# A change to a kernel

A Trainium2 kernel in raw Bass for eight cores. Each change is traced through the code before it is run; then its result is given, and at the end why.

## The inputs

From the reference program:

~~~python
kernel_name = 'mk_xattn_ffn_d2_seqx_r8_2c94a7'
~~~

The reference program's inputs, by name, type and shape, before any split over the cores:

~~~text
x: float32 [32, 128, 128]
ctx_1024: float32 [32, 128, 128]
L0_xattn_Wq: float32 [128, 128]
L0_xattn_bq: float32 [128]
L0_xattn_Wk: float32 [128, 128]
L0_xattn_bk: float32 [128]
L0_xattn_Wv: float32 [128, 128]
L0_xattn_bv: float32 [128]
L0_xattn_Wo: float32 [128, 128]
L0_xattn_bo: float32 [128]
L0_ffn_clip_x: float32 [1]
L0_ffn_clip_down: float32 [1]
L0_ffn_w_gate: float32 [352, 128]
L0_ffn_w_up: float32 [352, 128]
L0_ffn_w_down: float32 [128, 352]
L1_xattn_Wq: float32 [128, 128]
L1_xattn_Wk: float32 [128, 128]
L1_xattn_Wv: float32 [128, 128]
L1_xattn_bv: float32 [128]
L1_xattn_Wo: float32 [128, 128]
L1_xattn_bo: float32 [128]
L1_ffn_gate_w: float32 [16, 128]
L1_ffn_expert_bias: float32 [16]
L1_ffn_w1: float32 [16, 128, 128]
L1_ffn_w2: float32 [16, 128, 128]
L1_ffn_w3: float32 [16, 128, 128]
L1_ffn_sw1: float32 [128, 128]
L1_ffn_sw2: float32 [128, 128]
L1_ffn_sw3: float32 [128, 128]
~~~

## The kernel

This version passes the check below. Parts that the changes do not touch are left out, as marked.

~~~python
from contextlib import ExitStack, contextmanager
import concourse.bass as bass
from concourse import mybir
F32 = mybir.dt.float32
F16 = mybir.dt.float16
BF16 = mybir.dt.bfloat16
ALU = mybir.AluOpType
ACT = mybir.ActivationFunctionType
AX = mybir.AxisListType
P = 128
B = 32
S = 128
D = 128
H = 16
DK = D // H
HG = 4
NG = H // HG
CB = 4
CT = CB * S
NC = B // CB
CORES = 8
OWN = NC // CORES
OB = B // CORES
# ... lines 24 to 27 left out
E = 16
TOPK = 4
R = HG * DK
MROW = 3 * R
# ... lines 32 to 37 left out
EPS = 1e-5
# ... lines 39 to 41 left out
BIG = 1e30
LOSCALE = 2048.0
# ... lines 44 to 51 left out
def build(nc, x, ctxT, w, consts, outT):
    ds = bass.ds
    with ExitStack() as top:
        def sb(name, shape, dt=F32):
            return top.enter_context(nc.sbuf_tensor(name, shape, dt))
        def sem(name):
            return top.enter_context(nc.semaphore(name))
        X = sb("X", [P, B, D])
        XOWN = sb("XOWN", [P, OB, D])
        STATS = sb("STATS", [P, 2, B, 6])
        MV0, MV1 = sb("MV0", [P, B, 2]), sb("MV1", [P, B, 2])
        CMX = sb("CMX", [P, NC])
        MEAN = sb("MEAN", [P, OB])
        RSTD = sb("RSTD", [P, OB])
        VAR, NWS = sb("VAR", [P, OB]), sb("NWS", [P, OB])
        CONST = sb("CONST", [P, 3, CB])
        packed = sb("packed", [P, PACKED])
        identf = packed[:, 0:P]
# ... lines 70 to 78 left out
        onesf = sb("onesf", [P, P])
# ... lines 80 to 82 left out
        HL = sb("HL", [P, 2, 4, CT], F16)
# ... lines 84 to 89 left out
        HOWN = sb("HOWN", [P, NI, CT])
        EXPERTS = E + 1
        n_w = EXPERTS * D
        w_hi, w_lo = (sb(f"experts_{part}", [P, 3 * n_w], F16) for part in ("hi", "lo"))
        SEL = sb("SEL", [P, E, P], F16)
        GW = sb("GW", [P, E])
        EB = sb("EB", [P, E])
        sel_col = sb("sel_col", [P, E])
        PS = top.enter_context(nc.psum_tensor("PS", [P, 8 * 512], F32))
        bank = [PS[:, n * 512:(n + 1) * 512] for n in range(8)]
        def chunk_root(dve, moments, b, step):
            nc.vector.tensor_copy(MEAN[:, :], moments[:, b:b + CB, 0])
            nc.vector.tensor_scalar(VAR[:, :], moments[:, b:b + CB, 1], EPS, None, ALU.add).then_inc(step, 1)
            dve.wait_ge(step, 2)
            nc.vector.tensor_tensor(NWS[:, :], RSTD[:, :], RSTD[:, :], ALU.mult).then_inc(step, 1)
            dve.wait_ge(step, 3)
            nc.vector.scalar_tensor_tensor(NWS[:, :], NWS[:, :], -0.5, VAR[:, :], ALU.mult, ALU.mult).then_inc(step, 1)
# ... lines 107 to 112 stand in the diff
        q_hi, q_lo, k_hi, k_lo = range(4)
        RING_V = 3
        V_SLOT1 = NC % RING_V
        def k_stores(scratch, u):
            rows = scratch.rearrange("(m n d) t -> m d n t", n=3, d=DK)
            return [(rows[:, :, n, :], HL[:, u, part, :]) for n, part in ((0, k_hi), (2, k_hi), (1, k_lo))]
        def q_stores(scratch, u):
            rows = scratch.rearrange("(m n d) t -> m d n t", n=3, d=DK)
            return [(rows[:, :, n, :], HL[:, u, part, :]) for n, part in ((0, q_hi), (1, q_hi), (2, q_lo))]
        def k_loads(scratch, u):
            return [(KP[u][0:MROW, :, :], scratch.rearrange("(g r) t -> r g t", g=NG))]
        def q_loads(scratch, u):
            rows = scratch.rearrange("(g h r) t -> h r g t", g=NG, h=HG)
            step = MROW // HG
            return [(QD[u][step * h:step * (h + 1), :, h, :], rows[h]) for h in range(HG)]
        K_PIECE, V_PIECE, XT_PIECE, Q_PIECE = range(4)
# ... lines 129 to 135 stand in the diff
            nb = B if first else OB
            chunks = nb // CB
            TL = 3 if first else OB
            if first:
                PIECES = [(4 * c + p - (5 if c else 9), c, p) for c in range(chunks) for p in range(4)]
                PIECES += [(4 * chunks + p - 5, chunks, p) for p in (K_PIECE, V_PIECE)]
            else:
                PIECES = []
            order = {(c, p): n for n, (_, c, p) in enumerate(PIECES)}
# ... lines 145 to 154 left out
            LAST = nb + TL + 3
# ... lines 156 to 167 left out
            with ExitStack() as own:
                def osb(name, shape, dt=F32):
                    return own.enter_context(nc.sbuf_tensor(f"{name}{L}", shape, dt))
                XN = osb("XN", [P, 2, CB, D])
# ... lines 172 to 211 left out
                with nc.Block() as block:
# ... lines 213 to 290 left out
                    def _(pool):
                        count = [0]
                        def link(ins):
                            count[0] += 1
                            ins.then_inc(pstep, 1)
                            pool.wait_ge(pstep, count[0])
                        def normalise(which, moments, aggregated, c, out, done):
                            b = slice(c * CB, (c + 1) * CB)
                            full = [P, CB, D]
                            var, mean = moments[:, b, 1], moments[:, b, 0]
                            v, r = NWT[:, which, 0, :], NWT[:, which, 1, :]
                            pool.wait_ge(aggregated, (c + 1) * CB)
                            link(nc.gpsimd.tensor_tensor(v, var, CONST[:, 0, :], ALU.add))
                            link(nc.gpsimd.tensor_tensor(r, v, CONST[:, 1, :], ALU.pow))
                            link(nc.gpsimd.tensor_tensor(v, v, r, ALU.mult))
                            link(nc.gpsimd.tensor_tensor(v, v, r, ALU.mult))
                            link(nc.gpsimd.tensor_tensor(v, v, CONST[:, 1, :], ALU.mult))
                            link(nc.gpsimd.tensor_tensor(v, v, CONST[:, 2, :], ALU.add))
                            link(nc.gpsimd.tensor_tensor(r, r, v, ALU.mult))
                            link(nc.gpsimd.tensor_tensor(out, X[:, b, :], mean.unsqueeze(2).to_broadcast(full), ALU.subtract))
                            nc.gpsimd.tensor_tensor(out, out, r.unsqueeze(2).to_broadcast(full), ALU.mult).then_inc(done, 1)
# ... lines 312 to 325 left out
                        def split_weights(n):
                            a, b = (("w1", "sw1"), ("w3", "sw3"), ("w2", "sw2"))[n]
                            hi, lo = (part[:, n * n_w:(n + 1) * n_w] for part in (w_hi, w_lo))
# ... lines 329 to 332 left out
                        def load_weights(n):
# ... lines 334 to 336 left out
                            raw = w_raw[:, :].rearrange("p (e i) -> p e i", i=D)
                            pool.dma_start(raw[:, 0:E, :], w[a]).then_inc(w_in, 16)
                            pool.dma_start(raw[:, E, :], w[b]).then_inc(w_in, 16)
                        if first:
# ... lines 341 to 354 left out
                                    if s == 7 + 8 * n:
                                        split_weights(n)
                            own_power(pool, last_root)
# ... lines 358 to 363 stand in the diff
                            n = order[c, p]
                            u = q_slot(c)
                            out = piece_bank(c, p)
                            if not first or n >= 4 and (c, p) != (1, V_PIECE):
                                wait(pe, kept, n)
                                wait(pe, low, sum(order[cp] < n for cp in LOWS))
                            if first and (c, p) == (1, V_PIECE):
                                pe.wait_ge(kept, order[0, XT_PIECE] + 1)
# ... lines 372 to 375 left out
                            weights = 1 if not first or c == chunks else 0
# ... lines 377 to 387 left out
                        def scores(b, half):
                            c = b // CB
                            u, tok = q_slot(c), slice(b % CB * S, (b % CB + 1) * S)
                            at = max_bank(b, half)
# ... lines 392 to 486 left out
                        for s in range(START, LAST):
# ... lines 488 to 490 left out
                            if first and 0 <= s < TL:
                                warm(WARM_FILL)
                            if not first and alive(s):
                                warm(WARM_STEP)
                            if alive(t_):
# ... lines 496 to 501 stand in the diff
                                turn_maxima(s - 1)
                            if alive(o):
                                product_v(o)
# ... lines 505 to 508 left out
                            if first and 0 <= s < TL:
                                warm(WARM_FILL)
# ... lines 511 to 514 left out
                            if first and s == LAST - 1:
                                pe.wait_ge(maxed, 2 * nb)
# ... lines 517 to 521 left out
                            if alive(t_):
                                scores_T(t_, 3)
                            if alive(o - 1):
# ... lines 525 to 530 stand in the diff
                            u = q_slot(c)
                            weights = 1 if not first or c == chunks else 0
                            act.wait_ge(piece_mm, order[c, p] + 1)
                            src = piece_bank(c, p)
                            if p == XT_PIECE:
                                ins = nc.scalar.copy(XNT[:, u, :], src)
                            if p in (K_PIECE, Q_PIECE):
                                part, bias = (k_hi, 1) if p == K_PIECE else (q_hi, 0)
                                if first and c >= 2:
                                    if p == K_PIECE:
                                        act.wait_ge(stored_k[u], 48 * (c // 2))
                                        act.wait_ge(spread, c - 1)
# ... lines 543 to 617 left out
                    def _(dve):
# ... lines 619 to 625 left out
                        def make_low(c, p):
                            weights = 1 if not first or c == chunks else 0
                            u = q_slot(c)
                            part, bias = (k_hi, 1) if p == K_PIECE else (q_hi, 0)
                            dve.wait_ge(kept, order[c, p] + 1)
                            nc.vector.scalar_tensor_tensor(HL[:, u, part + 1, :], piece_bank(c, p), bqk[:, weights, bias:bias + 1],
                                                           HL[:, u, part, :], ALU.add, ALU.subtract).then_inc(low, 1)
# ... lines 633 to 641 left out
                        def normalise(b):
                            dve.wait_ge(turned, b + 1)
                            wait(dve, of_turned, b - 1)
                            out = bank[6][:, 0:2 * S].rearrange("p (h v) -> p h v", v=HV)
                            nc.vector.reciprocal(REC[:, b % 2, :].unsqueeze(2), out[:, :, DK:DK + 1]).then_inc(recd, 1)
                            dve.wait_ge(recd, b + 1)
                            nc.vector.tensor_tensor(OQ[:, b % 2, :].rearrange("p (h d) -> p h d", d=DK), out[:, :, 0:DK],
                                                    REC[:, b % 2, :].unsqueeze(2).to_broadcast([P, H, DK]),
                                                    ALU.mult).then_inc(normed, 1)
# ... lines 651 to 690 left out
                        for s in range(START, LAST):
# ... lines 692 to 694 left out
                            if s == (START + OB if first else nb):
                                wait(dve, maxed, 0 if first else 2 * nb)
                                nc.vector.memset(bank[4][:, 0:2 * S], 0.0).then_inc(otz, 1)
# ... lines 698 to 709 left out
                            for b in stats_step.get(s, []):
                                moments_in(b)
                                if b == OB - 1:
                                    dve.wait_ge(agg0, OB)
# ... lines 714 to 719 stand in the diff
                            for c, p in at_step.get(s, []):
                                if (c, p) in low_order:
                                    make_low(c, p)
# ... lines 723 to 728 left out
                        if first:
# ... lines 730 to 735 left out
                            dve.wait_ge(agg1, nb)
# ... lines 737 to 761 left out
        ones_set, padded, made = sem("ones_set"), sem("short_tiles_padded"), sem("bias_operands_made")
# ... lines 763 to 777 left out
        def prepare_vector(dve):
            nc.vector.memset(CONST[:, 0, :], EPS)
            nc.vector.memset(CONST[:, 1, :], -0.5)
            nc.vector.memset(CONST[:, 2, :], 1.5)
            nc.vector.memset(onesf[:, :], 1.0).then_inc(const_made, 1)
            nc.vector.memset(WR[ROWS[-1]:P, NI - 1:2 * NI:NI, :], 0.0).then_inc(padded, 1)
        def prepare_biases(dve):
            dve.wait_ge(packed_in, 16 * len(packed_loads))
# ... lines 786 to 794 stand in the diff
                ins = nc.vector.tensor_scalar(BVW[:, L, :], identf, 0.0, bvc[:, L:L + 1], ALU.mult, ALU.add)
            ins.then_inc(made, 1)
        def prepare_pool(pool, root):
# ... lines 798 to 805 left out
            pool.wait_ge(root, 2)
            nc.gpsimd.memset(KP[1][MROW:MROW + 1, :, :], MSCALE).then_inc(rows_set[1], 1)
            pool.wait_ge(rows_set[1], 1)
        def ffn_weights_vector(dve):
            count = [0]
            def link(ins):
                count[0] += 1
                ins.then_inc(chain, 1)
# ... lines 814 to 835 left out
            def round_down():
                link(nc.vector.tensor_scalar(WDR[:, :], WDR[:, :], ISW[:, 2 * NI:], MAGIC, ALU.mult, ALU.add))
            def clip_tiles():
                linked()
                nc.vector.tensor_scalar(WR[:, :, :], WR[:, :, :], MAGIC, QMAX, ALU.subtract, ALU.min).then_inc(quantised, 1)
            def clip_down():
                nc.vector.tensor_scalar(WDR[:, :], WDR[:, :], MAGIC, QMAX, ALU.subtract, ALU.min).then_inc(quantised, 1)
# ... lines 843 to 856 stand in the diff
                link(nc.vector.tensor_scalar(SIG[:, :], SIG[:, :], 1.0, None, ALU.add))
            def sigmoid():
                linked()
                link(nc.vector.reciprocal(SIG[:, :], SIG[:, :]))
            return [largest, largest_down, scales, inverses, round_tiles(0), round_tiles(1), round_down, clip_tiles,
                    clip_down, diagonal, select_columns, select(0), select(1), sigmoid_sum, sigmoid]
        def ffn_weights_tensor(pe):
# ... lines 864 to 871 left out
            nc.tensor.matmul(bank[5][:, D:2 * D], onesf[:, :], sd_diag[:, :], start=True, stop=True).then_inc(w_turned, 1)
# ... lines 873 to 879 left out
        def ffn():
            LAST_TILE = NI - 1
            TURN, MUL = 1, 2
            RING = 4
            up_bank = bank[2:2 + RING]
            with ExitStack() as own:
                def osb(name, shape, dt=F32):
                    return own.enter_context(nc.sbuf_tensor(name, shape, dt))
# ... lines 888 to 901 left out
                turned, xq = sem("x_turned"), sem("x_integers")
                gate_mm, up_mm, silu = sem("gate_mm"), sem("up_mm"), sem("silu_done")
                hid, hid_last, up_kept = sem("hidden_made"), sem("hidden_last_made"), sem("up_last_kept")
# ... lines 905 to 927 left out
                with nc.Block() as block:
# ... lines 929 to 931 left out
                        def link(ins):
                            count[0] += 1
                            ins.then_inc(step, 1)
                            dve.wait_ge(step, count[0])
# ... lines 936 to 1047 left out
                        def gate_up(*which):
                            def stage(n):
                                for i in which:
                                    m, rows = n * NI + i, ROWS[i]
                                    if i == 0:
                                        pe.wait_ge(xq, n + 1)
                                    if m >= 2:
                                        pe.wait_ge(silu, m - 1)
                                    nc.tensor.matmul(bank[m % 2][0:rows, :], WGT[:, 0, P * i:P * i + rows], XQ[:, n % 2, :],
                                                     start=True, stop=True).then_inc(gate_mm, 1)
                                    up_read(pe, m - RING)
                                    nc.tensor.matmul(up_bank[m % RING][0:rows, :], WGT[:, 1, P * i:P * i + rows],
                                                     XQ[:, n % 2, :], start=True, stop=True).then_inc(up_mm, 1)
                            return stage
# ... lines 1062 to 1077 left out
                    def _(act):
                        def round_input(n):
                            if n >= 2:
                                act.wait_ge(turned, n - 1)
                            xn = XOWN[:, :, :] if n < OWN else X[:, n * CB:(n + 1) * CB, :]
# ... lines 1083 to 1088 left out
                        def gate_silu(*which):
                            def stage(n):
                                for i in which:
# ... lines 1092 to 1096 left out
                                    if i == LAST_TILE:
                                        act.wait_ge(up_mm, m + 1)
                                        product_done(act, m - 2 * NI)
                                        nc.scalar.copy(UL[0:rows, n % 2, :], up_bank[m % RING][0:rows, :]).then_inc(up_kept, 1)
# ... lines 1101 to 1108 left out
                        nc.scalar.activation(HQ[:, 1, :], HOWN[:, 1, :], ACT.Copy, bias=-MAGIC).then_inc(h_ints, 1)
        W1, W3, W2 = ([part[:, n * n_w:(n + 1) * n_w].rearrange("p (e i) -> p e i", i=D) for part in (w_hi, w_lo)]
                      for n in range(3))
        def moe():
# ... lines 1113 to 1137 stand in the diff
                HH, HL = (osb(n, [P, SLOTS, TOK], F16) for n in ("HH", "HLE"))
                YT = osb("YT", [P, TOK])
                xn, turned, x_kept, x_hi, x_lo = (sem(f"m_{n}") for n in ("normed", "turned", "xt_kept", "x_hi", "x_lo"))
                logits, chain, ex = sem("m_logits"), sem("router_chain"), sem("router_exp")
# ... lines 1142 to 1217 stand in the diff
                            down_mm(j)
                    @block.scalar
                    def _(act):
                        def make_silu(j):
                            act.wait_ge(gate_mm, j + 1)
                            if j >= 2:
# ... lines 1224 to 1259 stand in the diff
                            make_low(nc.gpsimd, j).then_inc(hid_lo, 1)
                    @block.vector
                    def _(dve):
                        count = [0]
                        def link(ins):
                            count[0] += 1
                            ins.then_inc(chain, 1)
                            dve.wait_ge(chain, count[0])
                        def make_product(j):
                            dve.wait_ge(up_mm, j + 1)
                            dve.wait_ge(silu, j + 1)
                            if j >= RING:
                                dve.wait_ge(hid, j - RING + 1)
                            nc.vector.tensor_tensor(HU[:, j % RING, :], bank[2 + j % 2][:, :], SL[:, j % 2, :],
                                                    ALU.mult).then_inc(product, 1)
                        def gate(j):
# ... lines 1276 to 1301 stand in the diff
                        link(nc.vector.memset(T8[:, :, TOPK:], -BIG))
# ... lines 1303 to 1341 stand in the diff
        ffn()
        layer(1)
        moe()
def kernel(**inputs):
# ... lines 1346 to 1351 left out
    hidden = i[:, None] <= i[None, :]
    hidden[0, 0] = False
# ... lines 1354 to 1373 left out
    for core in range(CORES):
# ... lines 1375 to 1382 left out
    outT = nc.dram_tensor("outT", (D, OB * S), F32, kind="ExternalOutput").ap()
# ... lines 1384 to 1388 left out
~~~

## The check

Each version is built for the chip and then run in the instruction-level simulator with its race detector on. The run must end, and the outputs must be finite and agree with the reference within bounds. A version can fail by a data race, a semaphore race, a deadlock, NaN or inf, wrong values, a read of memory that it has not written, or a refusal by the build. The simulator fills memory that was never written with NaN and refuses most reads of bytes that still belong to an earlier tile.

## Change 1, to the kernel above

~~~diff
--- before.py
+++ after.py
@@ -107,6 +107,24 @@
             dve.wait_ge(step, 4)
             nc.vector.scalar_tensor_tensor(RSTD[:, :], NWS[:, :], 1.5, RSTD[:, :], ALU.add, ALU.mult).then_inc(step, 1)
             dve.wait_ge(step, 5)
+        def begin_root(moments, b, batches, step):
+            nc.vector.tensor_copy(MEAN[:, batches], moments[:, b + batches.start:b + batches.stop, 0])
+            nc.vector.tensor_scalar(VAR[:, batches], moments[:, b + batches.start:b + batches.stop, 1], EPS, None,
+                                    ALU.add).then_inc(step, 1)
+        def part_power(pool, batches, step):
+            pool.wait_ge(step, 1)
+            nc.gpsimd.tensor_tensor(RSTD[:, batches], VAR[:, batches], CONST[:, 1, batches], ALU.pow).then_inc(step, 1)
+        def finish_root(dve, batches, step):
+            r, v, n = RSTD[:, batches], VAR[:, batches], NWS[:, batches]
+            dve.wait_ge(step, 2)
+            nc.vector.tensor_tensor(n, r, r, ALU.mult).then_inc(step, 1)
+            dve.wait_ge(step, 3)
+            nc.vector.scalar_tensor_tensor(n, n, -0.5, v, ALU.mult, ALU.mult).then_inc(step, 1)
+            dve.wait_ge(step, 4)
+            nc.vector.scalar_tensor_tensor(r, n, 1.5, r, ALU.add, ALU.mult).then_inc(step, 1)
+            dve.wait_ge(step, 5)
+        EARLY, FINAL = slice(0, OB - 1), slice(OB - 1, OB)
+        early_root, final_root = sem("early_root_moe"), sem("final_root_moe")
         def own_power(pool, step):
             pool.wait_ge(step, 1)
             nc.gpsimd.tensor_tensor(RSTD[:, :], VAR[:, :], CONST[:, 1, :], ALU.pow).then_inc(step, 1)
@@ -129,7 +147,7 @@
         WEIGHTS_FROM = B - 1
         LEAD = 11
         WARM_START, WARM_FILL, WARM_FFN, WARM_DOWN, WARM_L1, WARM_MOE = 10, 3, 5, 7, 9, 5
-        WARM_AFTER_DOWN, WARM_STEP = 11, 1
+        WARM_AFTER_DOWN, WARM_STEP, WARM_TAIL, WARM_HEAD = 11, 1, 2, 2
         def layer(L):
             t = f"L{L}"
             first = L == 0
@@ -358,6 +376,7 @@
                         else:
                             own_power(pool, root)
                             add_bias(0)
+                            part_power(pool, EARLY, early_root)
                     @block.tensor
                     def _(pe):
                         def piece(c, p):
@@ -496,6 +515,8 @@
                                 scores_T(t_, 0)
                             if alive(o - 2):
                                 project_out(o - 2)
+                            if not first and o == nb:
+                                warm(WARM_TAIL, bank[5][:, 0:P])
                             if alive(t_):
                                 scores_T(t_, 1)
                             if alive(s - 1) and not late(s):
@@ -525,6 +546,8 @@
                                 turn_normed(o - 1)
                             if alive(o):
                                 turn_out(o)
+                            if not first and o >= nb - 1:
+                                warm(2 * WARM_TAIL if s == LAST - 1 else WARM_TAIL, bank[5][:, 0:P])
                     @block.scalar
                     def _(act):
                         def keep_piece(c, p):
@@ -714,6 +737,12 @@
                                     normalise_own()
                             if alive(o - 2):
                                 moments_out(o - 2)
+                            if not first and o - 2 == OB - 2:
+                                dve.wait_ge(agg1, OB - 1)
+                                begin_root(MV1, 0, EARLY, early_root)
+                            if not first and o - 2 == OB - 1:
+                                dve.wait_ge(agg1, OB)
+                                begin_root(MV1, 0, FINAL, final_root)
                             for c in range(chunks + 1 if first else 0):
                                 if s == (4 * c - 4 if c > 1 else (-8, TL)[c]):
                                     spread_k(c)
@@ -786,9 +815,9 @@
             for L in range(2):
                 ins = nc.vector.tensor_scalar(BVW[:, L, :], identf, 0.0, bvc[:, L:L + 1], ALU.mult, ALU.add)
             ins.then_inc(made, 1)
-        def warm(matmuls):
+        def warm(matmuls, at=bank[7][:, 3 * P:4 * P]):
             for _ in range(matmuls):
-                nc.tensor.matmul(bank[7][:, 3 * P:4 * P], onesf[:, :], onesf[:, :], start=True, stop=True)
+                nc.tensor.matmul(at, onesf[:, :], onesf[:, :], start=True, stop=True)
         def prepare_biases(dve):
             dve.wait_ge(packed_in, 16 * len(packed_loads))
             for L in range(2):
@@ -843,14 +872,14 @@
             def diagonal():
                 nc.vector.tensor_scalar(sd_diag[:, :], identf, SW[:, 2 * NI:], None, ALU.mult).then_inc(sd_made, 1)
             def select_columns():
-                link(nc.vector.scalar_tensor_tensor(sel_col[:, :], identf[:, E:2 * E], 1.0 / LOSCALE,
-                                                    identf[:, 0:E], ALU.mult, ALU.add))
+                link(nc.vector.tensor_tensor(sel_col[:, :], identf[:, E:2 * E], identf[:, 0:E], ALU.add))
             def select(part):
                 def stage():
                     if part == 0:
                         linked()
                     e = slice(part * E // 2, (part + 1) * E // 2)
-                    nc.vector.tensor_copy(SEL[:, e, :], sel_col[:, e].unsqueeze(2).to_broadcast([P, E // 2, P]))
+                    nc.vector.tensor_scalar(SEL[:, e, :], sel_col[:, e].unsqueeze(2).to_broadcast([P, E // 2, P]),
+                                            1.0 / LOSCALE, None, ALU.mult)
                 return stage
             def sigmoid_sum():
                 dve.wait_ge(expd, 1)
@@ -1113,25 +1142,33 @@
             TOK = OB * S
             EN = E + 1
             SHARED = E
-            order = [SHARED] + list(range(E))
-            AHEAD = 5
+            AHEAD, LEAD_END = 7, 4
             RING = AHEAD + 2
             SLOTS = 4
-            POOL_LOWS = EN - 2
+            SPREAD_ROWS = 2 * E
+            BY_DVE = (EN - 3, EN - 1)
+            by_pool = [j for j in range(EN) if j not in BY_DVE]
+            PARTS = [slice(0, (OB - 1) * S), slice((OB - 1) * S, TOK)]
+            PART_BATCHES = [range(OB - 1), range(OB - 1, OB)]
+            YHALF = [slice(0, TOK // 2), slice(TOK // 2, TOK)]
+            gate_ups_at, made = [], AHEAD
+            for j in range(EN):
+                upto = min(EN, j + 1 + max(LEAD_END, AHEAD - j // 2))
+                gate_ups_at.append(range(made, max(made, upto)))
+                made = max(made, upto)
             with ExitStack() as own:
                 def osb(name, shape, dt=F32):
                     return own.enter_context(nc.sbuf_tensor(name, shape, dt))
-                XN = osb("XNR", [P, OB, D])
+                XN = XOWN
                 XT = osb("XTR", [P, TOK])
                 XH, XL = osb("XHR", [P, TOK], F16), osb("XLR", [P, TOK], F16)
                 T8 = osb("T8", [P, OB, 8])
-                RAW, ABOVE, EQ, SC = (osb(n, [P, OB, E]) for n in ("RAW", "ABOVE", "EQ", "SC"))
+                SC, SI, EX, EQ = (osb(n, [P, OB, E]) for n in ("SC", "SI", "EX", "EQ"))
                 BI, CUT = osb("BI", [P, OB, E + TOPK]), osb("CUT", [P, OB, E + TOPK])
                 CNT = osb("CNT", [P, OB])
-                GH = osb("GH", [P, OB, E], F16)
-                GP = osb("GP", [P, OB, 2 * E])
+                GG = osb("GG", [P, OB, 2 * E], F16)
                 GT = osb("GT", [P, TOK], F16)
-                SG, SD = osb("SG", [P, OB, E]), osb("SD", [P, OB, E])
+                identh = osb("identh", [P, P], F16)
                 SL = osb("SLE", [P, 2, TOK])
                 HU = osb("HU", [P, RING, TOK])
                 HE = osb("HE", [P, SLOTS, TOK])
@@ -1142,76 +1179,101 @@
                 gates, g_turned, g_kept = sem("gates"), sem("gates_turned"), sem("gates_kept")
                 gate_mm, up_mm, spread, down = sem("e_gate_mm"), sem("e_up_mm"), sem("gates_spread"), sem("e_down_mm")
                 silu, product, hid = sem("e_silu"), sem("e_product"), sem("e_hidden")
-                hid_hi, hid_lo, hid_lo_last = sem("e_hidden_hi"), sem("e_hidden_lo"), sem("e_hidden_lo_last")
-                yk, stored = sem("y_kept"), sem("out_stored")
-                root = sem("own_root_moe")
+                hid_hi, hid_lo, hid_lo_dve = sem("e_hidden_hi"), sem("e_hidden_lo"), sem("e_hidden_lo_dve")
+                yk, yk_dve, stored = sem("y_kept"), sem("y_kept_dve"), sem("out_stored")
+                ident_made, padded_gates = sem("half_identity"), sem("gates_padded")
                 full = [P, OB, E]
                 ybank, gbanks, rbank = bank[4], (bank[5], bank[6]), bank[7]
+                idle = bank[3][:, 0:P]
                 def low_made(eng, j):
-                    if j < POOL_LOWS:
-                        eng.wait_ge(hid_lo, j + 1)
+                    if j in BY_DVE:
+                        eng.wait_ge(hid_lo_dve, BY_DVE.index(j) + 1)
                     else:
-                        eng.wait_ge(hid_lo_last, j + 1 - POOL_LOWS)
+                        eng.wait_ge(hid_lo, by_pool.index(j) + 1)
+                def hidden(j):
+                    return HU[:, j % RING, :] if j == SHARED else HE[:, j % SLOTS, :]
                 def make_low(engine, j):
-                    return engine.tensor_tensor(HL[:, j % SLOTS, :], HE[:, j % SLOTS, :], HH[:, j % SLOTS, :], ALU.subtract)
+                    return engine.tensor_tensor(HL[:, j % SLOTS, :], hidden(j), HH[:, j % SLOTS, :], ALU.subtract)
                 with nc.Block() as block:
                     @block.tensor
                     def _(pe):
+                        def matmul(out, weights, moving, first, last):
+                            return nc.tensor.matmul(out, weights, moving, start=first, stop=last, skip_group_check=True)
                         def split_product(out, weights, e, hi, lo, first, last):
-                            nc.tensor.matmul(out, weights[0][:, e, :], hi, start=first, stop=False, skip_group_check=True)
-                            nc.tensor.matmul(out, weights[0][:, e, :], lo, start=False, stop=False, skip_group_check=True)
-                            return nc.tensor.matmul(out, weights[1][:, e, :], hi, start=False, stop=last,
-                                                    skip_group_check=True)
+                            matmul(out, weights[0][:, e, :], hi, first, False)
+                            matmul(out, weights[0][:, e, :], lo, False, False)
+                            return matmul(out, weights[1][:, e, :], hi, False, last)
                         def gate_up(j):
-                            k, e = j % 2, order[j]
+                            k = j % 2
                             if j >= 2:
                                 pe.wait_ge(silu, j - 1)
-                            split_product(bank[k][:, :], W1, e, XH[:, :], XL[:, :], True, True).then_inc(gate_mm, 1)
+                            split_product(bank[k][:, :], W1, j, XH[:, :], XL[:, :], True, True).then_inc(gate_mm, 1)
                             if j >= 2:
                                 pe.wait_ge(product, j - 1)
-                            split_product(bank[2 + k][:, :], W3, e, XH[:, :], XL[:, :], True, True).then_inc(up_mm, 1)
+                            split_product(bank[2 + k][:, :], W3, j, XH[:, :], XL[:, :], True, True).then_inc(up_mm, 1)
+                        def first_highs():
+                            pe.wait_ge(x_hi, 2)
+                            for k, weights in ((0, W1), (2, W3)):
+                                for part in range(2):
+                                    matmul(bank[k][:, :], weights[part][:, 0, :], XH[:, :], part == 0, False)
+                        def first_lows():
+                            pe.wait_ge(x_lo, 2)
+                            matmul(bank[0][:, :], W1[0][:, 0, :], XL[:, :], False, True).then_inc(gate_mm, 1)
+                            matmul(bank[2][:, :], W3[0][:, 0, :], XL[:, :], False, True).then_inc(up_mm, 1)
+                        def turn_x(part):
+                            for b in PART_BATCHES[part]:
+                                pe.wait_ge(xn, b + 1)
+                                ins = nc.tensor.transpose(rbank[:, b * S:(b + 1) * S], XN[:, b, :], identf)
+                            ins.then_inc(turned, 1)
+                        def route(part):
+                            pe.wait_ge(x_kept, part + 1)
+                            for b in PART_BATCHES[part]:
+                                ins = nc.tensor.matmul(gbanks[0][:, b * E:(b + 1) * E], XT[:, b * S:(b + 1) * S], GW[:, :],
+                                                       start=True, stop=True)
+                            ins.then_inc(logits, 1)
                         def spread_gates(j):
-                            e = order[j]
-                            if e == SHARED:
-                                return
-                            if j == 1:
+                            if j == 0:
                                 pe.wait_ge(g_kept, 1)
-                            if j >= 3:
+                                if SPREAD_ROWS > 2 * E:
+                                    pe.wait_ge(padded_gates, 1)
+                            if j >= 2:
                                 pe.wait_ge(hid, j - 1)
-                            nc.tensor.matmul(gbanks[j % 2][:, :], SEL[:, e, :], GT[:, :],
+                            nc.tensor.matmul(gbanks[j % 2][:, :], SEL[0:SPREAD_ROWS, j, :], GT[0:SPREAD_ROWS, :],
                                              start=True, stop=True).then_inc(spread, 1)
                         def down_mm(j):
                             k = j % SLOTS
                             low_made(pe, j)
-                            ins = split_product(ybank[:, :], W2, order[j], HH[:, k, :], HL[:, k, :], False, j == EN - 1)
-                            ins.then_inc(down, 1)
+                            if j < EN - 1:
+                                split_product(ybank[:, :], W2, j, HH[:, k, :], HL[:, k, :], False, False).then_inc(down, 1)
+                            else:
+                                for half in YHALF:
+                                    split_product(ybank[:, half], W2, j, HH[:, k, half], HL[:, k, half], False,
+                                                  True).then_inc(down, 1)
                         for b in range(OB):
                             nc.tensor.matmul(ybank[:, b * S:(b + 1) * S], X[:, b, :], identf, start=b == 0,
                                              stop=False, skip_group_check=True)
-                        for b in range(OB):
-                            pe.wait_ge(xn, b + 1)
-                            ins = nc.tensor.transpose(rbank[:, b * S:(b + 1) * S], XN[:, b, :], identf)
-                        ins.then_inc(turned, 1)
-                        pe.wait_ge(x_lo, 1)
-                        gate_up(0)
-                        pe.wait_ge(x_kept, 1)
-                        for b in range(OB):
-                            ins = nc.tensor.matmul(gbanks[0][:, b * E:(b + 1) * E], XT[:, b * S:(b + 1) * S], GW[:, :],
-                                                   start=True, stop=True)
-                        ins.then_inc(logits, 1)
+                        warm(WARM_HEAD, idle)
+                        turn_x(0)
+                        warm(WARM_HEAD, idle)
+                        turn_x(1)
+                        warm(WARM_HEAD, idle)
+                        route(0)
+                        first_highs()
+                        route(1)
+                        first_lows()
                         for j in range(1, AHEAD):
                             gate_up(j)
                         pe.wait_ge(gates, 1)
+                        pe.wait_ge(ident_made, 1)
                         for b in range(OB):
-                            ins = nc.tensor.transpose(rbank[0:2 * E, b * S:(b + 1) * S], GP[:, b, :], identf)
+                            ins = nc.tensor.matmul(rbank[0:2 * E, b * S:(b + 1) * S], GG[:, b, :], identh[:, :],
+                                                   start=True, stop=True)
                         ins.then_inc(g_turned, 1)
                         for j in range(EN):
-                            if j + AHEAD < EN:
-                                gate_up(j + AHEAD)
-                            if j < EN - 1:
+                            for n in gate_ups_at[j]:
+                                gate_up(n)
+                            if j != SHARED:
                                 spread_gates(j)
-                            if j == EN - 2:
-                                spread_gates(EN - 1)
                             if j >= 2:
                                 down_mm(j - 2)
                         for j in (EN - 2, EN - 1):
@@ -1224,36 +1286,48 @@
                                 act.wait_ge(product, j - 1)
                             nc.scalar.activation(SL[:, j % 2, :], bank[j % 2][:, :], ACT.Silu).then_inc(silu, 1)
                         def make_hi(j):
-                            act.wait_ge(hid, j + 1)
+                            if j == SHARED:
+                                act.wait_ge(product, j + 1)
+                            else:
+                                act.wait_ge(hid, j + 1)
                             if j >= SLOTS:
                                 act.wait_ge(down, j - SLOTS + 1)
-                            nc.scalar.copy(HH[:, j % SLOTS, :], HE[:, j % SLOTS, :]).then_inc(hid_hi, 1)
+                            nc.scalar.copy(HH[:, j % SLOTS, :], hidden(j)).then_inc(hid_hi, 1)
                         nc.scalar.activation(YT[:, 0:1], onesf[:, 0:1], ACT.Silu)
-                        act.wait_ge(turned, 1)
-                        nc.scalar.copy(XH[:, :], rbank[:, :]).then_inc(x_hi, 1)
-                        act.wait_ge(x_lo, 1)
-                        nc.scalar.copy(XT[:, :], rbank[:, :]).then_inc(x_kept, 1)
-                        for j in range(3):
+                        for n, part in enumerate(PARTS):
+                            act.wait_ge(turned, n + 1)
+                            nc.scalar.copy(XH[:, part], rbank[:, part]).then_inc(x_hi, 1)
+                            nc.scalar.copy(XT[:, part], rbank[:, part]).then_inc(x_kept, 1)
+                        for j in range(2):
                             make_silu(j)
                         act.wait_ge(ex, 1)
-                        nc.scalar.activation(EQ[:, :, :], SC[:, :, :], ACT.Silu).then_inc(ex, 1)
-                        for j in range(3, AHEAD):
+                        nc.scalar.activation(SI[:, :, :], SC[:, :, :], ACT.Silu).then_inc(ex, 1)
+                        for j in range(2, AHEAD):
                             make_silu(j)
                         act.wait_ge(g_turned, 1)
                         nc.scalar.copy(GT[0:2 * E, :], rbank[0:2 * E, :]).then_inc(g_kept, 1)
                         for j in range(EN):
-                            if j + AHEAD < EN:
-                                make_silu(j + AHEAD)
+                            for n in gate_ups_at[j]:
+                                make_silu(n)
                             make_hi(j)
                         act.wait_ge(down, EN)
-                        nc.scalar.copy(YT[:, :], ybank[:, :]).then_inc(yk, 1)
+                        nc.scalar.copy(YT[:, YHALF[0]], ybank[:, YHALF[0]]).then_inc(yk, 1)
                         act.wait_ge(yk, 1)
-                        act.dma_start(outT, YT[:, :]).then_inc(stored, 16)
-                        act.wait_ge(stored, 16)
+                        act.dma_start(outT[:, YHALF[0]], YT[:, YHALF[0]]).then_inc(stored, 16)
+                        act.wait_ge(stored, 32)
+                    @block.sync
+                    def _(sp):
+                        sp.wait_ge(yk_dve, 1)
+                        sp.dma_start(outT[:, YHALF[1]], YT[:, YHALF[1]]).then_inc(stored, 16)
+                        sp.wait_ge(stored, 32)
                     @block.gpsimd
                     def _(pool):
-                        own_power(pool, root)
-                        for j in range(POOL_LOWS):
+                        part_power(pool, FINAL, final_root)
+                        nc.gpsimd.tensor_copy(identh[:, :], identf).then_inc(ident_made, 1)
+                        if SPREAD_ROWS > 2 * E:
+                            pool.wait_ge(ident_made, 1)
+                            nc.gpsimd.memset(GT[2 * E:, :], 0.0).then_inc(padded_gates, 1)
+                        for j in by_pool:
                             pool.wait_ge(hid_hi, j + 1)
                             if j >= SLOTS:
                                 pool.wait_ge(down, j - SLOTS + 1)
@@ -1276,26 +1350,31 @@
                             dve.wait_ge(product, j + 1)
                             if j >= SLOTS:
                                 low_made(dve, j - SLOTS)
-                            if order[j] == SHARED:
-                                ins = nc.vector.tensor_copy(HE[:, j % SLOTS, :], HU[:, j % RING, :])
-                            else:
-                                dve.wait_ge(spread, j)
-                                ins = nc.vector.tensor_tensor(HE[:, j % SLOTS, :], HU[:, j % RING, :],
-                                                              gbanks[j % 2][:, :], ALU.mult)
-                            ins.then_inc(hid, 1)
-                        nc.vector.memset(GT[:, :], 0.0)
+                            dve.wait_ge(spread, j + 1)
+                            nc.vector.tensor_tensor(HE[:, j % SLOTS, :], HU[:, j % RING, :], gbanks[j % 2][:, :],
+                                                    ALU.mult).then_inc(hid, 1)
+                        def low_here(j):
+                            dve.wait_ge(hid_hi, j + 1)
+                            dve.wait_ge(down, j - SLOTS + 1)
+                            make_low(nc.vector, j).then_inc(hid_lo_dve, 1)
+                        def normalise(batches):
+                            for b in batches:
+                                nc.vector.tensor_scalar(XN[:, b, :], X[:, b, :], MEAN[:, b:b + 1], RSTD[:, b:b + 1],
+                                                        ALU.subtract, ALU.mult).then_inc(xn, 1)
+                        def x_low(n):
+                            dve.wait_ge(x_hi, n + 1)
+                            nc.vector.tensor_tensor(XL[:, PARTS[n]], rbank[:, PARTS[n]], XH[:, PARTS[n]],
+                                                    ALU.subtract).then_inc(x_lo, 1)
                         nc.vector.memset(BI[:, :, E:], -BIG)
-                        chunk_root(dve, MV1, 0, root)
-                        for b in range(OB):
-                            nc.vector.tensor_scalar(XN[:, b, :], X[:, b, :], MEAN[:, b:b + 1], RSTD[:, b:b + 1],
-                                                    ALU.subtract, ALU.mult).then_inc(xn, 1)
-                        dve.wait_ge(x_hi, 1)
-                        nc.vector.tensor_tensor(XL[:, :], rbank[:, :], XH[:, :], ALU.subtract).then_inc(x_lo, 1)
-                        make_product(0)
-                        dve.wait_ge(logits, 1)
-                        nc.vector.tensor_copy(RAW[:, :, :], gbanks[0][:, 0:OB * E])
-                        link(nc.vector.tensor_tensor(BI[:, :, 0:E], gbanks[0][:, 0:OB * E].rearrange("p (b e) -> p b e", b=OB),
-                                                     EB[:, :].unsqueeze(1).to_broadcast(full), ALU.add))
+                        finish_root(dve, EARLY, early_root)
+                        normalise(PART_BATCHES[0])
+                        finish_root(dve, FINAL, final_root)
+                        normalise(PART_BATCHES[1])
+                        x_low(0)
+                        x_low(1)
+                        dve.wait_ge(logits, 2)
+                        raw = gbanks[0][:, 0:OB * E].rearrange("p (b e) -> p b e", b=OB)
+                        link(nc.vector.tensor_tensor(BI[:, :, 0:E], raw, EB[:, :].unsqueeze(1).to_broadcast(full), ALU.add))
                         for b in range(OB):
                             ins = nc.vector.max(T8[:, b, :], BI[:, b, 0:E])
                         link(ins)
@@ -1303,39 +1382,33 @@
                         for b in range(OB):
                             ins = nc.vector.match_replace(CUT[:, b, :], T8[:, b, :], BI[:, b, :], BIG)
                         link(ins)
-                        link(nc.vector.tensor_tensor(ABOVE[:, :, :], CUT[:, :, 0:E], BI[:, :, 0:E], ALU.is_equal))
-                        link(nc.vector.scalar_tensor_tensor(SC[:, :, :], ABOVE[:, :, :], -BIG, RAW[:, :, :],
-                                                            ALU.mult, ALU.add))
+                        make_product(0)
+                        link(nc.vector.scalar_tensor_tensor(SC[:, :, :], CUT[:, :, 0:E], -BIG, raw, ALU.add, ALU.add))
                         link(nc.vector.tensor_reduce(CNT[:, :], SC[:, :, :], AX.X, ALU.max))
                         nc.vector.scalar_tensor_tensor(SC[:, :, :], SC[:, :, :], -1.0, CNT[:, :].unsqueeze(2).to_broadcast(full),
                                                        ALU.add, ALU.subtract).then_inc(ex, 1)
                         make_product(1)
-                        dve.wait_ge(ex, 1)
-                        link(nc.vector.reciprocal(SG[:, :, :], SC[:, :, :]))
+                        dve.wait_ge(ex, 2)
+                        link(nc.vector.tensor_tensor(EX[:, :, :], SC[:, :, :], SI[:, :, :], ALU.subtract))
+                        link(nc.vector.reciprocal(EX[:, :, :], EX[:, :, :]))
+                        link(nc.vector.tensor_tensor(EX[:, :, :], SI[:, :, :], EX[:, :, :], ALU.mult))
+                        link(nc.vector.tensor_reduce(CNT[:, :], EX[:, :, :], AX.X, ALU.add))
+                        link(nc.vector.reciprocal(CNT[:, :], CNT[:, :]))
                         make_product(2)
-                        dve.wait_ge(ex, 2)
-                        link(nc.vector.tensor_tensor(SG[:, :, :], EQ[:, :, :], SG[:, :, :], ALU.mult))
-                        link(nc.vector.tensor_scalar(SD[:, :, :], SG[:, :, :], -1.0, 1.0, ALU.mult, ALU.add))
-                        link(nc.vector.reciprocal(SD[:, :, :], SD[:, :, :]))
-                        link(nc.vector.tensor_tensor(EQ[:, :, :], SG[:, :, :], SD[:, :, :], ALU.mult))
-                        link(nc.vector.tensor_reduce(CNT[:, :], EQ[:, :, :], AX.X, ALU.add))
-                        link(nc.vector.reciprocal(CNT[:, :], CNT[:, :]))
-                        link(nc.vector.tensor_tensor(EQ[:, :, :], EQ[:, :, :], CNT[:, :].unsqueeze(2).to_broadcast(full),
-                                                     ALU.mult))
-                        link(nc.vector.tensor_copy(GH[:, :, :], EQ[:, :, :]))
-                        nc.vector.tensor_copy(GP[:, :, 0:E], GH[:, :, :])
-                        link(nc.vector.tensor_tensor(GP[:, :, E:], EQ[:, :, :], GH[:, :, :], ALU.subtract))
-                        nc.vector.tensor_scalar(GP[:, :, E:], GP[:, :, E:], LOSCALE, None, ALU.mult).then_inc(gates, 1)
+                        link(nc.vector.scalar_tensor_tensor(EQ[:, :, :], EX[:, :, :], LOSCALE,
+                                                            CNT[:, :].unsqueeze(2).to_broadcast(full), ALU.mult, ALU.mult))
+                        link(nc.vector.tensor_copy(GG[:, :, 0:E], EQ[:, :, :]))
+                        nc.vector.tensor_tensor(GG[:, :, E:], EQ[:, :, :], GG[:, :, 0:E], ALU.subtract).then_inc(gates, 1)
                         for j in range(3, AHEAD):
                             make_product(j)
-                        for j in range(EN):
+                        for j in range(EN - 1):
                             gate(j)
-                            if j + AHEAD < EN:
-                                make_product(j + AHEAD)
-                        for j in range(POOL_LOWS, EN):
-                            dve.wait_ge(hid_hi, j + 1)
-                            dve.wait_ge(down, j - SLOTS + 1)
-                            make_low(nc.vector, j).then_inc(hid_lo_last, 1)
+                            for n in gate_ups_at[j]:
+                                make_product(n)
+                        for j in BY_DVE:
+                            low_here(j)
+                        dve.wait_ge(down, EN + 1)
+                        nc.vector.tensor_copy(YT[:, YHALF[1]], ybank[:, YHALF[1]]).then_inc(yk_dve, 1)
         k_scratch, q_scratch = ([nc.dram_tensor(f"{n}_scratch{u}", [3 * D, CT], F16, kind="Internal").ap()
                                  for u in range(2)] for n in "kq")
         layer(0)
~~~

### Trace

1. Hunks in order.
- `begin_root`, `part_power`, `finish_root`: the last-norm root is split into batches 0..2 and 3. They touch MEAN, VAR, NWS, RSTD and the new semaphores `early_root`, `final_root`.
- Layer 1: Pool runs `part_power(EARLY)`, PE adds `warm` on bank 5, DVE adds `begin_root` after `moments_out`.
- `warm` gains an `at` operand.
- `sel_col` and SEL: the scale 1/2048 now covers both gate rows.
- MoE constants: AHEAD 7, RING 9, shared expert last (16), BY_DVE (14, 16), `gate_ups_at`; XN becomes XOWN; GG and `identh` replace GH and GP.
- MoE PE: `turn_x`, `route`, `first_highs`, `first_lows`, 32-row spread, split last product.
- MoE ACT, SP, Pool and DVE: new order of copies, lows and gate arithmetic; output in two halves.

2. Root split. DVE raises `early_root` to 1 after VAR. Pool waits 1, writes RSTD[:, 0:3] and raises it to 2. In the MoE, DVE waits 2, 3, 4, 5 with its three operations giving 3, 4, 5. `final_root` counts the same way on column 3. Could the Pool write hit RSTD still read by layer 1's `normalise_own`? That runs earlier on DVE, a strict FIFO, and Pool starts only after the later VAR operation. `begin_root` waits `agg1` 3 and 4 just after `moments_out(2)` and `moments_out(3)`. The body of `moments_out` is left out; the counts fit one increment per batch.

3. Warm matmuls in layer 1. At `o >= nb - 1` the last `product_v` has been issued, which needs the exponentials of all four batches, so the score banks look finished. The bank 5 users are in lines left out, so this is not fully closed. In the MoE `idle` is bank 3, first used later by `gate_up(1)` on the same PE queue. It closes there.

4. `gate_ups_at`, run by hand: j=0 gives 7, 1 gives 8, 2 none, 3 gives 9, 4 none, 5 gives 10, 6 none, 7 gives 11, 8 gives 12, 9 gives 13, 10 gives 14, 11 gives 15, 12 gives 16, then none. All of 7..16 occur once, on PE, ACT and DVE alike.

5. Does the prefix deadlock? PE runs `gate_up(1..6)` before `wait_ge(gates, 1)`. `gate_up(6)` needs product 5, that is product index 4, which DVE makes after raising `gates`. DVE raises `gates` after products 0, 1, 2, which need `up_mm` 3. `gate_up(2)` needs only silu 1 and product 1. ACT makes silu 0 and 1, then waits `ex` 1, raised before `make_product(1)`. DVE then waits `ex` 2, which ACT supplies. No cycle.

6. Main loop. At j=12 PE runs `gate_up(16)`, needing silu 15 and product 15; product 14 follows `gate(10)`, which needs spread 11, issued at PE j=10. ACT `make_silu(16)` needs product 15, also ready. `gate(15)` needs spread 16 and low 11. `spread_gates(15)` needs `hid` 14. No wait reaches ahead of its producer.

7. Ring of lows. Pool makes 0..13 and 15, so `hid_lo` reaches 15 and `by_pool.index(15) + 1` is 15. DVE makes 14 and 16 after `gate(15)`. `low_here(14)` needs `hid_hi` 15 and `down` 11; PE gives `down` 11 at j=12. `down_mm(14)` is at j=16, after spread 15 is out. `low_here(16)` needs `hid_hi` 17 and `down` 13. `make_hi(16)` needs product 17 and `down` 13. Gates 4..15 wait on lows 0..11, all Pool's, so DVE never waits on itself.

8. Buffers. HU slot 7 holds product 16; its previous tenant is product 7. `make_product(16)` waits `hid` 8, after `gate(7)` read it. HE slot 0 is not written for 16. HH and HL slot 0 were last read by `down_mm(12)`, covered by `down` 13. The reuse is ordered.

9. GT loses its memset. Does the spread read unwritten rows? ACT writes GT[0:32], and the matmul reads GT[0:32] with SEL[0:32]; SPREAD_ROWS is 32. PE waits `g_kept`. The read is closed.

10. Gate values. CUT is BIG where selected, so `(CUT - BIG) + raw` is raw there and about -1e30 elsewhere. With z = raw - 1 - max, SI = z·σ and SC - SI = z(1-σ), so SI divided by that is e^z. Unselected: denominator -1e30, numerator zero, result zero; z ≤ -1 keeps the divisor off zero. EQ is 2048 times the gate, at most about 2048, finite in fp16. GG holds high and residual, and SEL's 1/2048 undoes the scale for both. The identity product is fp16 by fp16 into fp32, which is legal, and Pool writes `identh` before `ident_made`.

11. `raw` is read from bank 5 until the SC line; `spread_gates(0)` overwrites bank 5 only after `g_kept`, which follows `gates`. The rbank rewrite waits `gates`, behind both `x_low` calls, and `x_kept` 2. Both close.

12. Same-bank traffic. `turn_x(1)` writes bank 7 columns 384:512 while ACT may copy columns 0:384. DVE `x_low` may read bank 7 beside ACT's XT copy; the removed `x_lo` wait had ordered these two. At the end ACT reads half 0 of bank 4 at `down` 17 while PE writes half 1. The Trainium skill's PSUM page calls same bank and quadrant a collision on silicon, even between reads. No byte overlaps between a writer and a reader: reads follow `turned`, `down` 17 and `down` 18. Whether the detector works by bank decides this. The old `warm` writes only columns 3P:4P of bank 7 with no wait, which suggests shared banks judged by bytes, but bank 7's other users are left out. It stays open as the main risk.

13. Output and space. `down` totals 16 + 2 = 18, matching `EN + 1`. `stored` is awaited only at its full 32. YT halves are disjoint, each stored after its own copy. HU grows 4096 bytes; XNR alone gives back 2048, so growth is small. `first_highs` opens banks 0 and 2 with one start each; `first_lows` continues them, and `route(1)` between writes bank 5.

14. Weighing: counts, ring reuse and arithmetic all close. The riskiest new access is the ACT read of ybank's first half, ordered in bytes by `act.wait_ge(down, EN)`. Bank sharing ranks first among possible faults (B), the unseen bank 5 users second. The forecast is a pass.

Verdict before the run: it passes the check (chance of passing: 73 in 100).

### Result

The version failed with a data race.

~~~text
PsumBankConflict: PSUM bank conflict (core 0): PE WRITE(PS) and the earlier Activation READ(PS) both use PSUM bank 7, partitions 0-31, and nothing orders them: the earlier instruction is Activation instruction #358 and engine PE is only synchronized with Activation instructions through #355.
Prior Instruction I-5277 : ACT TensorCopy out=[dt.float32@XTR_set:[[512, 128], [1, 384]]] in=[dt.float32@PS_set+3584:[[4096, 128], [1, 384]]]  update:S[m_xt_kept]++1
Current Instruction I-5021 :  PE Matmult wait:S[m_normed]>=4 out=[dt.float32@PS_set+3968:[[4096, 128], [1, 128]]] in=[dt.float32@packed_set:[[1162, 128], [1, 128]], dt.float32@XOWN_set+384:[[512, 128], [1, 128]]] start_tensor_calc=True stop_tensor_calc=True is_transpose=True tile_size=(128, 128) tile_position=(0, 0)  update:S[m_turned]++1
~~~

## Trying a fix

Step 12 found this fault: PE #I-5021 is `turn_x(1)`'s transpose at offset 3968, ACT I-5277 the `XT` copy of columns 0:384 at 3584. PE's knowledge stops at ACT #355, while the read is #358. The step's other unordered pairs, `x_low` and `ybank`, need ordering too.

~~~diff
--- before.py
+++ after.py
@@ -1186,4 +1186,5 @@
                 ybank, gbanks, rbank = bank[4], (bank[5], bank[6]), bank[7]
                 idle = bank[3][:, 0:P]
+                xbanks = (rbank, gbanks[1])
                 def low_made(eng, j):
                     if j in BY_DVE:
@@ -1224,5 +1225,5 @@
                             for b in PART_BATCHES[part]:
                                 pe.wait_ge(xn, b + 1)
-                                ins = nc.tensor.transpose(rbank[:, b * S:(b + 1) * S], XN[:, b, :], identf)
+                                ins = nc.tensor.transpose(xbanks[part][:, b * S:(b + 1) * S], XN[:, b, :], identf)
                             ins.then_inc(turned, 1)
                         def route(part):
@@ -1247,5 +1248,7 @@
                                 split_product(ybank[:, :], W2, j, HH[:, k, :], HL[:, k, :], False, False).then_inc(down, 1)
                             else:
-                                for half in YHALF:
+                                for n, half in enumerate(YHALF):
+                                    if n == 1:
+                                        pe.wait_ge(yk, 1)
                                     split_product(ybank[:, half], W2, j, HH[:, k, half], HL[:, k, half], False,
                                                   True).then_inc(down, 1)
@@ -1297,6 +1300,6 @@
                         for n, part in enumerate(PARTS):
                             act.wait_ge(turned, n + 1)
-                            nc.scalar.copy(XH[:, part], rbank[:, part]).then_inc(x_hi, 1)
-                            nc.scalar.copy(XT[:, part], rbank[:, part]).then_inc(x_kept, 1)
+                            nc.scalar.copy(XH[:, part], xbanks[n][:, part]).then_inc(x_hi, 1)
+                            nc.scalar.copy(XT[:, part], xbanks[n][:, part]).then_inc(x_kept, 1)
                         for j in range(2):
                             make_silu(j)
@@ -1364,5 +1367,6 @@
                         def x_low(n):
                             dve.wait_ge(x_hi, n + 1)
-                            nc.vector.tensor_tensor(XL[:, PARTS[n]], rbank[:, PARTS[n]], XH[:, PARTS[n]],
+                            dve.wait_ge(x_kept, n + 1)
+                            nc.vector.tensor_tensor(XL[:, PARTS[n]], xbanks[n][:, PARTS[n]], XH[:, PARTS[n]],
                                                     ALU.subtract).then_inc(x_lo, 1)
                         nc.vector.memset(BI[:, :, E:], -BIG)
~~~

Part 1 now goes to bank 6, rewritten by `spread_gates(1)` only after PE has seen `x_kept` 2 and `x_lo` 2. `x_low` follows the ACT copies of its bank. In bank 4 the second half waits for `yk` 1, which needs only `down` 17, so no cycle arises, and DVE's `down` 18 comes after the ACT read. The remaining risks are wrong values, hidden so far, and the unseen bank 5 users of layer 1, which the run likely passed already. Chance of passing: 84 in 100.

The patched version passed the check.

The run confirms that the patched version is ordered under the check's bank rule; the patched version was not run on a chip. The patch cures the fault. It gives up three overlaps: PE's second half of the last product with ACT's copy of the first, DVE's copy of the second half with ACT's copy of the first, and `x_low` with the `XT` copy of its part. No run tested the `x_kept` or `yk` wait alone. That layer 1's bank 5 users had likely passed was a guess at left-out lines.

## Why change 1 failed

The rule that decides is bank and partitions, as the message states. The Trainium skill's PSUM page says that different engines on one bank and quadrant at once raise `PSUM_COLLISION` even at disjoint columns, and that colliding reads mostly return wrong data. Before the change one `turned` followed all four transposes, `x_lo` held back the `XT` copy, and one copy emptied `ybank` after the whole last product.

The trace in hindsight. Step 12 found the pair and the skill's bank rule, then excused it with "No byte overlaps" and a guess that `warm` shows banks judged by bytes. The first is no defence under the rule it had just cited, and the second rests on lines left out. Printed code settled the ordering: before `turn_x(1)` PE waits on nothing that ACT raises after reading bank 7.

The step's other two pairs were unordered too, though the message names neither. It missed three more. `x_low(0)` waits only on `x_hi` 1, so DVE may read bank 7 while `turn_x(1)` writes it, or while ACT makes its `XH` copy of part 1 from it; and nothing ordered DVE's copy of half 1 of `ybank` after ACT's copy of half 0. The patched version parts the first two by bank and orders the third: PE waits for `yk` 1 before the half 1 product whose `down` 18 DVE awaits.

Step 14 named the `ybank` read, not the `turn_x(1)` write, as the riskiest access, and let it pass as ordered in bytes by `act.wait_ge(down, EN)`. That wait covers the first half only, and PE may still be writing the second half in the same bank.

To carry over. When one PSUM tile is split so that a reader starts before the writer ends, check that the writer's next part waits for that reader or lies in another bank or in other quadrants, and that two readers on different engines are kept apart in the same way; disjoint columns of one bank and quadrant do not separate two engines.
